# A change to a kernel

A Trainium2 kernel in raw Bass. Each change is traced through the code before it is run; then its result is given, and at the end why.

## The inputs

From the reference program:

~~~python
kernel_name = 'mk_xattn_seq_d1_seqx_r4_48f312'
~~~

The reference program's inputs, by name, type and shape:

~~~text
x: float32 [32, 256, 256]
ctx_1024: float32 [32, 77, 256]
mask_BxSxS2_bk0: bool [32, 256, 77]
L0_xattn_qn_w: float32 [256]
L0_xattn_qn_b: float32 [256]
L0_xattn_cn_w: float32 [256]
L0_xattn_cn_b: float32 [256]
L0_xattn_n2_w: float32 [256]
L0_xattn_n2_b: float32 [256]
L0_xattn_q_w: float32 [256, 256]
L0_xattn_kv_w: float32 [256, 512]
L0_xattn_proj_w: float32 [256, 256]
L0_xattn_proj_b: float32 [256]
L0_xattn_fc1_w: float32 [256, 1024]
L0_xattn_fc1_b: float32 [1024]
L0_xattn_fc2_w: float32 [1024, 256]
L0_xattn_fc2_b: float32 [256]
~~~

## The kernel

This version passes the check below. Parts that the changes do not touch are left out, as marked.

~~~python
import concourse.bass as bass
from concourse import mybir
from contextlib import ExitStack
def xattn_block(nc, x, ctx, maskT, qn_w, qn_b, cn_w, cn_b, n2_w, n2_b, q_w, kv_w, proj_w, proj_b,
                fc1_w, fc1_b, fc2_w, fc2_b, out):
    F32 = mybir.dt.float32
    F32R = mybir.dt.float32r
    ALU = mybir.AluOpType
    ACT = mybir.ActivationFunctionType
    X = mybir.AxisListType.X
    B, N, C = x.shape
    M = ctx.shape[1]
    HID = fc1_w.shape[1]
    H, D = 16, 16
    P = 128
# ... lines 16 to 20 left out
    NB = 2
    PAIRS = B // NB
    TT = NB * N // P
    TB = N // P
    KC = C // P
    HC = HID // P
    G = H * D // P
    TN = TT * P
    MX = M + 1
    STEP, QPART = 8, 3
    MPART = STEP - QPART
    RROWS = M // MPART * STEP + QPART + M % MPART
# ... lines 33 to 35 left out
    RG = 6
    RBANKS = TT * RG // 2
    QUADS = H // 4
    PB = NB * H // 2
    E = 2 * D
    NSLOT = 3
    es = ExitStack()
    with es:
        def sb(name, shape, dt=F32):
            return es.enter_context(nc.sbuf_tensor(name, shape, dt))
        def sem(name):
            return es.enter_context(nc.semaphore(name))
        qw_hi, qw_lo = sb("qw_hi", [P, KC, C], F32R), sb("qw_lo", [P, KC, C], F32R)
        kvw_hi, kvw_lo = sb("kvw_hi", [P, KC, 2 * C], F32R), sb("kvw_lo", [P, KC, 2 * C], F32R)
        pw_hi, pw_lo = sb("pw_hi", [P, G, C], F32R), sb("pw_lo", [P, G, C], F32R)
# ... lines 51 to 53 left out
        bias = sb("bias", [P, 2 * G + HC])
        bv = sb("bv", [MX, C])
        projb = sb("projb", [P, C])
        fc2b = sb("fc2b", [P, C])
        ident = sb("ident", [P, P])
        neg_half = sb("neg_half", [P, TT + NB])
# ... lines 60 to 65 stand in the diff
        mask_u8 = sb("mask_u8", [RROWS, NB, N], maskT.dtype)
        stats = sb("stats", [P, TT + NB, 6])
        moms = sb("moms", [P, TT + NB, 2])
        rstd = sb("rstd", [P, TT + NB])
        stats2 = sb("stats2", [P, TT, 6])
        moms2 = sb("moms2", [P, TT, 2])
        rstd2 = sb("rstd2", [P, TT])
        o_tok = sb("o_tok", [P, 2, G * N // 32, 32])
# ... lines 74 to 76 left out
        cT_hi, cT_lo = sb("cT_hi", [P, KC, NB * MX], F32R), sb("cT_lo", [P, KC, NB * MX], F32R)
        with ExitStack() as before_o:
            q_hi, q_lo = (before_o.enter_context(nc.sbuf_tensor(n, [P, G, TN], F32R)) for n in ("q_hi", "q_lo"))
        oT_hi = [sb(f"oT_hi{b}", [P, G, N], F32R) for b in range(NB)]
        oT_lo = [sb(f"oT_lo{b}", [P, G, N], F32R) for b in range(NB)]
        k_hi, k_lo = sb("k_hi", [P, G, NB, MX], F32R), sb("k_lo", [P, G, NB, MX], F32R)
        QM = sb("QM", [SROWS, H, TN], F32R)
        KM = sb("KM", [SROWS, H, NB, MX], F32R)
        KR = sb("KR", [RROWS, H, NB, MX], F32R)
        V = sb("V", [MX, NB, H, E])
# ... lines 87 to 92 stand in the diff
        o_mix, oT = g_f
        with ExitStack() as before_g:
            def raw(name, k, n):
                return before_g.enter_context(nc.sbuf_tensor(name, [P, k, n], F32))
            raw_w1, raw_w2 = raw("raw_w1", KC, HID), raw("raw_w2", HC, C)
            raw_q, raw_kv, raw_p = raw("raw_q", KC, C), raw("raw_kv", KC, 2 * C), raw("raw_p", G, C)
            pat_m, pat_r = raw("pat_m", D, MPART), raw("pat_r", D, MPART)
            pat_m_cols, pat_r_cols = (t[:].rearrange("p i r -> p (i r)").unsqueeze(1) for t in (pat_m, pat_r))
            count = raw("count", 1, MX)
            bv_in = raw("bv_in", KC, MX)
            fc1b = raw("fc1b", 1, HC)
            vec_rows = before_g.enter_context(nc.sbuf_tensor("vec_rows", [6 * KC + HC, P], F32))
        g_hi, g_lo = sb("g_hi", [P, HC, TN], F32R), sb("g_lo", [P, HC, TN], F32R)
        qd = nc.dram_tensor("qd", [2, H * D, TN], F32, kind="Internal").ap()
        kd = nc.dram_tensor("kd", [2, H * D, NB * MX], F32, kind="Internal").ap()
        sd = nc.dram_tensor("sd", [(H + 1) * TT, P], F32, kind="Internal").ap()
        ST = [es.enter_context(nc.psum_tensor(f"ST{k}", [P, 512], F32)) for k in range(2)]
        F = [es.enter_context(nc.psum_tensor(f"F{k}", [P, 512], F32)) for k in range(2)]
        A = [es.enter_context(nc.psum_tensor(f"A{k}", [P, 512], F32)) for k in range(4)]
        cT_cols = A[2][:, 0:KC * NB * MX].rearrange("p (k n) -> p k n", k=KC)
        k_cols = A[2][:, 0:G * NB * MX].rearrange("p (g n) -> p g n", g=G)
        XT = (A[3], A[1])
        Q = (A[3], F[1])
        VP = A[2]
        RB = (ST[0], ST[1], A[0], A[3])
        PROJ = (A[1], A[2])
        HT = (A[3], A[0])
        SHT = A[1]
        FC1 = (F[0], F[1], A[3], A[0])
        LAST = (A[1], A[2], ST[0], ST[1])
        def max_bank(r):
            return RB[r % 4] if r < 8 else ST[r % 2]
# ... lines 125 to 129 left out
        rows_loaded = sem("rows_loaded")
        vecs_mm = sem("vecs_mm")
        vecs_done = sem("vecs_done")
        bv_in_done = sem("bv_in_done")
        bias_mm = sem("bias_mm")
        w_hi_done = sem("w_hi_done")
# ... lines 136 to 141 stand in the diff
        mask_loaded = sem("mask_loaded")
        mask_max = sem("mask_max")
        mask_qk = sem("mask_qk")
        stats_done = sem("stats_done")
        moms_done = sem("moms_done")
        rstd_step = sem("rstd_step")
# ... lines 148 to 154 left out
        xT_mm = sem("xT_mm")
        xT_hi_done = sem("xT_hi_done")
# ... lines 157 to 161 left out
        q_hi_done = sem("q_hi_done")
        q_lo_done = sem("q_lo_done")
        k_stored = sem("k_stored")
        q_stored = sem("q_stored")
        v_mm = sem("v_mm")
        v_done = sem("v_done")
        qr_loaded = sem("qr_loaded")
        qm_loaded = sem("qm_loaded")
        r_mm = sem("r_mm")
        max_done = sem("max_done")
        shift_done = sem("shift_done")
        shiftT_mm = sem("shiftT_mm")
        shiftT_done = sem("shiftT_done")
        shift_stored = sem("shift_stored")
# ... lines 176 to 196 left out
        gelu_done = sem("gelu_done")
# ... lines 198 to 200 left out
        y_done = sem("y_done")
        y_stored = sem("y_stored")
        QM_LOADS, QR_LOADS, K_STORES, Q_STORES = 6 * 16, 8 * 16, 2 * 16, 4 * 16
        MASK_PARTS = 4
        MAX_PARTS = 3
        def least(n):
            return max(n, 0) if isinstance(n, int) else n
# ... lines 208 to 221 left out
        def gather_k_for_maxima(eng, j):
            eng.wait_ge(k_stored, K_STORES * (j + 1))
            for_max = KR[:].bitcast(F32).rearrange("p h b m -> p h (b m)")
            per_head = kd[0].rearrange("(h d) n -> d h n", d=D)
            for a in range(QPART):
                eng.dma_start(for_max[a::STEP, a:H - 1:3], per_head[:, a:H - 1:3]).then_inc(qr_loaded, 16)
            eng.dma_start(for_max[2::STEP, H - 1:H], per_head[:, H - 1:H]).then_inc(qr_loaded, 16)
        def gather_k_for_scores(eng, j):
            eng.wait_ge(s_mm, PB * j)
            for a, part in enumerate((0, 0, 1)):
                eng.dma_start(KM[a::STEP].bitcast(F32).rearrange("p h b m -> p h (b m)"),
                              kd[part].rearrange("(h d) n -> d h n", d=D)).then_inc(qm_loaded, 16)
        def spread_shift(eng, j):
            eng.wait_ge(shiftT_done, j + 1)
            eng.dma_start(sd, shiftT.bitcast(F32)).then_inc(shift_stored, 16)
            eng.wait_ge(shift_stored, 16 * (j + 1))
            eng.dma_start(QM[SHIFT:ALIVE].bitcast(F32).rearrange("o h (t p) -> o (h t) p", p=P),
                          sd[0:H * TT].unsqueeze(0)).then_inc(shift_loaded, 16)
            eng.dma_start(QM[ALIVE:SROWS].bitcast(F32).rearrange("o h (t p) -> o h t p", p=P),
                          sd[H * TT:].unsqueeze(0).unsqueeze(0).to_broadcast([1, H, TT, P])).then_inc(shift_loaded, 16)
        block = es.enter_context(nc.Block())
        @block.sync
        def _(sp):
            def x_rows(j):
                return x.rearrange("b (t p) c -> p (b t) c", p=P)[:, bass.ts(j, TT), :]
            def load_xa(j):
                if not isinstance(j, int):
                    sp.wait_ge(consts, CONSTS)
                sp.wait_ge(xT_mm, KC * j)
                sp.dma_start(xa[:], x_rows(j)).then_inc(xa_loaded, 16)
            def load_xin(j, par):
                if not isinstance(j, int):
                    sp.wait_ge(consts, CONSTS)
                sp.wait_ge(y_stored, least(32 * (j - 1)))
                sp.dma_start(xin[par][:], x_rows(j)).then_inc(xin_loaded, 16)
            def load_ctx(j):
                if not isinstance(j, int):
                    sp.wait_ge(consts, CONSTS)
                sp.wait_ge(cT_mm, j)
                sp.dma_start(cn[:], ctx.rearrange("b m c -> m b c")[:, bass.ts(j, NB), :]).then_inc(ctx_loaded, 16)
            def load_mask(j):
                if not isinstance(j, int):
                    sp.wait_ge(consts, CONSTS)
                sp.wait_ge(mask_qk, MASK_PARTS * j)
# ... lines 266 to 268 left out
            def store_k(j):
                sp.wait_ge(k_lo_done, G * (j + 1))
                for part, src in enumerate((k_hi, k_lo)):
                    sp.dma_start(kd[part].rearrange("(g p) n -> p g n", p=P),
                                 src[:].bitcast(F32).rearrange("p g b m -> p g (b m)")).then_inc(k_stored, 16)
            def store_q(j, g):
                for part, src, done in ((0, q_hi, q_hi_done), (1, q_lo, q_lo_done)):
                    sp.wait_ge(done, G * j + g + 1)
                    sp.dma_start(qd[part, g * P:(g + 1) * P], src[:, g].bitcast(F32)).then_inc(q_stored, 16)
            def gather_q_for_maxima(j):
                sp.wait_ge(q_stored, Q_STORES * (j + 1))
                per_head = qd[0].rearrange("(h d) n -> d h n", d=D)
                for a in range(QPART):
                    sp.dma_start(QR[a::STEP, 0:RG - 1].bitcast(F32), per_head[:, a:H - 1:3]).then_inc(qr_loaded, 16)
                sp.dma_start(QR[2::STEP, RG - 1:RG].bitcast(F32), per_head[:, H - 1:H]).then_inc(qr_loaded, 16)
            def gather_q_for_scores(j):
                sp.wait_ge(mask_qk, MASK_PARTS * (j + 1))
                for a, part in enumerate((0, 1, 0)):
                    sp.dma_start(QM[a::STEP].bitcast(F32),
                                 qd[part].rearrange("(h d) n -> d h n", d=D)).then_inc(qm_loaded, 16)
            def store(j, par, half):
                sp.wait_ge(consts, CONSTS)
                sp.wait_ge(y_done, 2 * j + half + 1)
                dst = out.rearrange("b (t p) c -> p (b t) c", p=P)
                sp.dma_start(dst[:, bass.ds(j * TT + half * 2, 2), :], xin[par][:, 2 * half:2 * half + 2]).then_inc(y_stored, 16)
            load_ctx(0)
            load_xa(0)
            for dst, src in ((raw_kv, kv_w), (raw_q, q_w)):
                sp.dma_start(dst[:], src.rearrange("(k p) n -> p k n", p=P)).then_inc(qkv_loaded, 16)
            sp.wait_ge(consts, 1)
            load_mask(0)
            for dst, src in ((raw_w1, fc1_w), (raw_w2, fc2_w)):
                sp.dma_start(dst[:], src.rearrange("(k p) n -> p k n", p=P)).then_inc(mlp_loaded, 16)
            for qq in range(2):
                for i in range(4):
                    rows = slice(32 * i + 16 * qq, 32 * i + 16 * qq + 16)
                    sp.dma_start(raw_p[rows], proj_w.rearrange("(q g i d) c -> q i d g c", q=2, g=G, i=4)[qq, i]).then_inc(pw_loaded, 16)
            load_ctx(1)
# ... lines 307 to 317 stand in the diff
                    load_ctx(j + 2)
                    load_xa(j + 2)
                if prep:
                    store_k(j + 1)
                    store_q(j + 1, 0)
                    gather_k_for_maxima(sp, j + 1)
                    store_q(j + 1, 1)
                    gather_q_for_maxima(j + 1)
                    gather_k_for_scores(sp, j + 1)
                if mlp:
                    store(j - 1, 1 - par, 0)
# ... lines 329 to 332 left out
                if mlp:
                    store(j - 1, 1 - par, 1)
                if prep:
                    spread_shift(sp, j + 1)
                    load_xin(j + 1, 1 - par)
            pairs_of(sp, body)
            for t in range(TT):
                sp.wait_ge(y_done, 2 * (PAIRS - 1) + t + 1)
                sp.dma_start(out.rearrange("b (t p) c -> p (b t) c", p=P)[:, (PAIRS - 1) * TT + t:(PAIRS - 1) * TT + t + 1, :],
                             xin[1][:, t:t + 1]).then_inc(y_stored, 16)
            sp.wait_ge(y_stored, 32 * (PAIRS - 1) + 16 * TT)
        @block.gpsimd
        def _(pool):
            pool.memset(mask_u8[:], 0).then_inc(consts, 1)
            pool.memset(ident[:], 0.0).then_inc(consts, 1)
# ... lines 348 to 353 left out
            pool.memset(k_hi[:].bitcast(F32), 0.0).then_inc(consts, 1)
# ... lines 355 to 359 left out
            for pat in (pat_m, pat_r):
                pool.affine_select(out=pat[:], in_=pat[:], compare_op=ALU.not_equal, fill=-BIG, base=-QPART,
                                   pattern=[[-STEP, D], [-1, MPART]], channel_multiplier=1).then_inc(consts, 1)
            pool.affine_select(out=V[:].rearrange("p b h e -> p (b h e)"), in_=V[:].rearrange("p b h e -> p (b h e)"),
                               compare_op=ALU.not_equal, fill=float(M), base=-M,
                               pattern=[[0, NB * H * E]], channel_multiplier=1).then_inc(consts, 1)
            pool.memset(count[:, :, M:MX], float(M)).then_inc(consts, 1)
            pool.wait_ge(consts, 16)
            pool.memset(pat_m_cols[:, 0, M:MX], 0.0).then_inc(consts, 1)
            pool.memset(pat_r_cols[:, 0, M:MX], 0.0).then_inc(consts, 1)
# ... lines 370 to 375 left out
            def rstd_x(j):
# ... lines 377 to 379 left out
                pool.tensor_tensor(rstd[:], moms[:, :, 1], eps[:], ALU.add).then_inc(rstd_step, 1)
# ... lines 381 to 424 left out
        def _(act):
# ... lines 426 to 438 left out
            def mlp_weight_high(n):
                act.wait_ge(mlp_loaded, 2 * 16)
                hi, _, raw, k = mlp_weight_part(n)
                if n < 4:
                    act.activation(hi, raw, ACT.Copy, scale=vecs[:, 4, k:k + 1]).then_inc(w_hi_done, 1)
                else:
                    act.activation(hi, raw, ACT.Copy).then_inc(w_hi_done, 1)
            def k_high(j):
                act.wait_ge(k_mm, j + 1)
                act.wait_ge(k_stored, K_STORES * j)
                for g in range(G):
                    act.activation(k_hi[:, g, :, 0:M], k_cols[:, g].rearrange("p (b m) -> p b m", m=MX)[:, :, 0:M], ACT.Identity,
                                   bias=bias[:, G + g:G + g + 1]).then_inc(k_hi_done, 1)
            def q_high(j, g):
                act.wait_ge(q_mm, G * j + g + 1)
                act.wait_ge(q_stored, Q_STORES * j)
                act.activation(q_hi[:, g], Q[g][:], ACT.Identity, bias=bias[:, g:g + 1]).then_inc(q_hi_done, 1)
            def shift_rows(j):
                act.wait_ge(shiftT_mm, j + 1)
                act.wait_ge(shift_stored, 16 * j)
                act.activation(shiftT, SHT[0:(H + 1) * TT, 0:P], ACT.Copy).then_inc(shiftT_done, 1)
            def exp(j, p):
                quad = p // 2
                act.wait_ge(s_mm, PB * j + p + 1)
                act.wait_ge(pv_mm, least(NB * QUADS * j + quad - NSLOT + 1))
                act.activation(probs[:, quad % NSLOT, 2 * (p % 2):2 * (p % 2) + 2],
                               ST[p % 2][0:MX].rearrange("p (h n) -> p h n", n=N), ACT.Exp, scale=SCALE).then_inc(exp_done, 1)
            def high_o(j, b, nxt):
                act.wait_ge(q_stored, Q_STORES * nxt)
                act.wait_ge(oT_done, NB * j + b + 1)
                act.wait_ge(proj_mm, least(NB * (j - 1) + b + 1))
                act.activation(oT_hi[b][:].rearrange("p g n -> p (g n)"), oT[:], ACT.Copy).then_inc(o_hi_done, 1)
            def mask_for_maxima(j, n):
                act.wait_ge(mask_loaded, 16 * MPART * (j + 1))
                act.wait_ge(r_mm, RBANKS * j)
                groups = slice(n * (RG // MAX_PARTS), (n + 1) * (RG // MAX_PARTS))
                act.activation(QR[:, groups], mask_u8[:].rearrange("p b n -> p (b n)").unsqueeze(1).to_broadcast([RROWS, RG // MAX_PARTS, TN]),
                               ACT.Copy).then_inc(mask_max, 1)
            def mask_for_scores(j):
                act.wait_ge(mask_loaded, 16 * MPART * (j + 1))
                act.wait_ge(s_mm, PB * j)
                for n in range(MASK_PARTS):
                    heads = slice(n * (H // MASK_PARTS), (n + 1) * (H // MASK_PARTS))
                    act.activation(QM[0:RROWS, heads], mask_u8[:].rearrange("p b n -> p (b n)").unsqueeze(1).to_broadcast([RROWS, H // MASK_PARTS, TN]),
# ... lines 483 to 486 left out
            def gelu(j, k):
                act.wait_ge(f1_mm, HC * j + k + 1)
                act.wait_ge(g_lo_done, least(HC * j + max(k - 1, 0)))
                act.wait_ge(o_lo_done, NB * (j + 1))
                b1 = bias[:, 2 * G + k:2 * G + k + 1]
                act.activation(g_f[k % 2][:], FC1[k % 4][:], ACT.Gelu, bias=b1).then_inc(gelu_done, 1)
                if k < HC - 2:
                    act.activation(g_hi[:, k], FC1[k % 4][:], ACT.Gelu, bias=b1).then_inc(g_hi_done, 1)
            act.activation(KM[:].rearrange("p h b m -> p (h b) m"), pat_m_cols[0:SROWS, :, 0:MX].to_broadcast([SROWS, H * NB, MX]),
                           ACT.Copy).then_inc(pat_done, 1)
            for n in range(MAX_PARTS):
                mask_for_maxima(0, n)
            act.wait_ge(setup_done, 2 + 1)
# ... lines 500 to 513 stand in the diff
                    if prep and p in (1, 5, 7):
                        mask_for_maxima(j + 1, (1, 5, 7).index(p))
                    if prep and p == 3:
                        k_high(j + 1)
                    if prep and p == 5:
                        q_high(j + 1, 0)
# ... lines 520 to 528 left out
                act.wait_ge(setup_done, ALL_READY)
# ... lines 530 to 540 left out
        def _(dve):
# ... lines 542 to 558 left out
            def normalise_ctx(j):
                dve.wait_ge(rstd_step, 2 * (j + 1))
                for b in range(NB):
                    dve.tensor_scalar(cn[:, b], cn[:, b], moms[0:M, TT + b, 0:1], rstd[0:M, TT + b:TT + b + 1],
                                      ALU.subtract, ALU.mult).then_inc(cn_done, 1)
            def normalise_x(j):
                dve.wait_ge(rstd_step, 2 * (j + 1))
                for t in range(TT):
                    dve.tensor_scalar(xa[:, t], xa[:, t], moms[:, t, 0:1], rstd[:, t:t + 1],
                                      ALU.subtract, ALU.mult).then_inc(xn_done, 1)
            def cT_split(j):
                dve.wait_ge(cT_mm, j + 1)
                dve.wait_ge(shift_stored, 16 * j)
                per_batch = cT_cols.rearrange("p k (b m) -> p (k b) m", m=MX)
                dve.tensor_reduce(per_batch[:, :, M:MX], per_batch[:, :, 0:M], X, ALU.add).then_inc(c_sum_done, 1)
                dve.wait_ge(c_sum_done, j + 1)
                dve.tensor_copy(cT_hi[:], cT_cols).then_inc(cT_hi_done, 1)
# ... lines 576 to 584 stand in the diff
                for g in range(G):
                    dve.scalar_tensor_tensor(out=k_lo[:, g, :, 0:M], in0=k_cols[:, g].rearrange("p (b m) -> p b m", m=MX)[:, :, 0:M],
                                             scalar=bias[:, G + g:G + g + 1], in1=k_hi[:, g, :, 0:M].bitcast(F32),
                                             op0=ALU.add, op1=ALU.subtract).then_inc(k_lo_done, 1)
            def q_low(j, g):
                dve.wait_ge(q_hi_done, G * j + g + 1)
                dve.scalar_tensor_tensor(out=q_lo[:, g], in0=Q[g][:], scalar=bias[:, g:g + 1],
                                         in1=q_hi[:, g].bitcast(F32), op0=ALU.add, op1=ALU.subtract).then_inc(q_lo_done, 1)
            def v_values(j):
                dve.wait_ge(v_mm, j + 1)
                dve.wait_ge(pv_mm, NB * QUADS * j)
                dve.tensor_tensor(V[:, :, :, 0:D], VP[0:MX].rearrange("p (b h d) -> p b h d", b=NB, d=D),
                                  bv[:].rearrange("p (h d) -> p h d", d=D).unsqueeze(1).to_broadcast([MX, NB, H, D]),
                                  ALU.add).then_inc(v_done, 1)
            def row_max(j, r):
                t, c = divmod(r, RG // 2)
                n = 6 if c < 2 else 4
                dve.wait_ge(shiftT_mm, j)
                dve.wait_ge(r_mm, RBANKS * j + r + 1)
                dve.tensor_reduce(shift[:, 6 * c:6 * c + n, t], max_bank(r)[:, 0:n * MX].rearrange("p (h m) -> p h m", m=MX)[:, :, 0:M],
                                  X, ALU.max).then_inc(max_done, 1)
            def shifts(j):
                dve.wait_ge(max_done, RBANKS * (j + 1))
                dve.tensor_scalar(shift[:, H], shift[:, 0], GONE, None, ALU.is_gt).then_inc(shift_done, 1)
                dve.wait_ge(shift_done, 2 * j + 1)
                dve.tensor_scalar(shift[:, 0:H], shift[:, 0:H], FLOOR, -1.0, ALU.max, ALU.mult).then_inc(shift_done, 1)
            def o_tokens(j, b):
# ... lines 612 to 617 left out
                dve.reciprocal(o_inv[:], o_tok[:, :, :, D:D + 1]).then_inc(o_inv_done, 1)
            def o_columns(j, b):
# ... lines 620 to 622 left out
                dve.tensor_tensor(o_mix[:].rearrange("p (n q d) -> p q n d", q=2, d=D), o_tok[:, :, :, 0:D],
                                  o_inv[:].to_broadcast([P, 2, G * N // 32, D]), ALU.mult).then_inc(o_mix_done, 1)
# ... lines 625 to 627 left out
            def add_x(j, par, half):
# ... lines 629 to 631 left out
                dve.tensor_tensor(rows, PROJ[half][:].rearrange("p (t c) -> p t c", c=C), rows, ALU.add).then_inc(x1_done, 1)
            def h_moments(j, par, half):
                dve.wait_ge(x1_done, 2 * j + half + 1)
                dve.wait_ge(rstd2_step, 4 * j)
                for t in (2 * half, 2 * half + 1):
                    dve.bn_stats(stats2[:, t], xin[par][:, t]).then_inc(stats2_done, 1)
# ... lines 638 to 641 left out
            def h_normalise(j, par, half):
                dve.wait_ge(rstd2_step, 4 * j + 2 * half + 2)
                dve.wait_ge(o_mix_done, NB * (j + 1))
                for t in (2 * half, 2 * half + 1):
                    dve.tensor_scalar(hn[:, t], xin[par][:, t], moms2[:, t, 0:1], rstd2[:, t:t + 1],
                                      ALU.subtract, ALU.mult).then_inc(hn_done, 1)
# ... lines 648 to 650 left out
            def g_high(j, k):
                dve.wait_ge(gelu_done, HC * j + k + 1)
                dve.tensor_copy(g_hi[:, k], g_f[k % 2][:]).then_inc(g_hi_done, 1)
            def g_low(j, k):
                dve.wait_ge(gelu_done, HC * j + k + 1)
                dve.wait_ge(g_hi_done, HC * j + k + 1)
                low(g_lo[:, k], g_f[k % 2][:], g_hi[:, k]).then_inc(g_lo_done, 1)
            def add_x1(j, par, half):
                dve.wait_ge(f2_mm, 2 * j + half + 1)
                dve.wait_ge(x1b_done, j + 1)
                rows = xin[par][:, 2 * half:2 * half + 2]
                dve.tensor_tensor(rows, F[half][:].rearrange("p (t c) -> p t c", c=C), rows, ALU.add).then_inc(y_done, 1)
            def weight_low(lo, raw, hi, nw, k, n):
                dve.wait_ge(w_hi_done, n)
                dve.scalar_tensor_tensor(out=lo, in0=raw, scalar=vecs[:, nw, k:k + 1], in1=hi.bitcast(F32),
                                         op0=ALU.mult, op1=ALU.subtract).then_inc(setup_done, 1)
            def proj_weight_low():
                dve.wait_ge(w_hi_done, 2 * KC + 1)
                low(pw_lo[:], raw_p[:], pw_hi[:]).then_inc(setup_done, 1)
            def mlp_weight_low(n):
                hi, lo, raw, k = mlp_weight_part(n)
                weight_low(lo, raw, hi, 4, k, 2 * KC + 1 + n + 1)
            def fc1_bias_evacuate():
# ... lines 674 to 682 stand in the diff
            normalise_x(0)
            for k in range(KC):
                weight_low(kvw_lo[:, k], raw_kv[:, k], kvw_hi[:, k], 2, k, k + 1)
# ... lines 686 to 721 stand in the diff
                    k_low(j + 1)
                    q_low(j + 1, 0)
                if prep:
                    q_low(j + 1, 1)
                o_tokens(j, 0)
# ... lines 727 to 732 left out
                if mlp:
                    add_x1(j - 1, 1 - par, 0)
                add_x(j, par, 0)
                h_moments(j, par, 0)
                if prep:
                    row_max(j + 1, 0)
                    row_max(j + 1, 1)
                add_x(j, par, 1)
                h_moments(j, par, 1)
                if prep:
                    row_max(j + 1, 2)
                h_normalise(j, par, 0)
                if prep:
                    row_max(j + 1, 3)
                h_normalise(j, par, 1)
# ... lines 748 to 757 stand in the diff
                    shifts(j + 1)
                g_low(j, 0)
                if prep:
                    v_values(j + 1)
                g_low(j, 1)
                if ahead:
                    normalise_ctx(j + 2)
                g_low(j, 2)
                if ahead:
                    normalise_x(j + 2)
# ... lines 768 to 775 left out
            for t in range(TT):
                dve.wait_ge(f2_mm, 2 * (PAIRS - 1) + t + 1)
                dve.tensor_tensor(xin[1][:, t], LAST[t][:, 0:C], xin[1][:, t], ALU.add).then_inc(y_done, 1)
        @block.tensor
        def _(pe):
            def product(dst, terms):
                n = 0
                for (a_hi, a_lo), (b_hi, b_lo) in terms:
                    for a, b in ((a_hi, b_hi), (a_hi, b_lo), (a_lo, b_hi)):
                        last = pe.matmul(dst, a, b, start=(n == 0), stop=(n == 3 * len(terms) - 1))
                        n += 1
                return last
            def cT(j):
                pe.wait_ge(cn_done, NB * (j + 1))
                for k in range(KC):
                    for b in range(NB):
                        last = pe.transpose(cT_cols[:, k, b * MX:b * MX + M], cn[:, b, k * P:(k + 1) * P], ident[0:M, 0:M])
                last.then_inc(cT_mm, 1)
            def xT(j, k):
                pe.wait_ge(xn_done, TT * (j + 1))
                for t in range(TT):
                    last = pe.transpose(XT[k][:, t * P:(t + 1) * P], xa[:, t, k * P:(k + 1) * P], ident[:])
                last.then_inc(xT_mm, 1)
            def k_proj(j):
                pe.wait_ge(cT_lo_done, j + 1)
                for g in range(G):
                    cols = slice(g * P, (g + 1) * P)
                    last = product(k_cols[:, g],
                                   [((kvw_hi[:, k, cols], kvw_lo[:, k, cols]), (cT_hi[:, k], cT_lo[:, k])) for k in range(KC)])
                last.then_inc(k_mm, 1)
            def v_proj(j):
                for b in range(NB):
                    rows = slice(b * MX, (b + 1) * MX)
                    last = product(VP[0:MX, b * C:(b + 1) * C],
                                   [((cT_hi[:, k, rows], cT_lo[:, k, rows]), (kvw_hi[:, k, C:], kvw_lo[:, k, C:])) for k in range(KC)])
                last.then_inc(v_mm, 1)
            def q_proj(j, g):
                pe.wait_ge(xT_lo_done, KC * (j + 1))
                cols = slice(g * P, (g + 1) * P)
                product(Q[g][:], [((qw_hi[:, k, cols], qw_lo[:, k, cols]), (xT_hi[:, k], xT_lo[:, k]))
                                  for k in range(KC)]).then_inc(q_mm, 1)
            def maxima(j, r):
                t, c = divmod(r, RG // 2)
# ... lines 819 to 825 stand in the diff
                elif r >= 4:
                    pe.wait_ge(max_done, RBANKS * j + (r - 3 if r < 10 else r - 1))
                for half in range(2):
                    h = 6 * c + 3 * half
# ... lines 830 to 835 stand in the diff
                pe.transpose(SHT[0:(H + 1) * TT, 0:P], shift[:].rearrange("p h t -> p (h t)"), ident[:]).then_inc(shiftT_mm, 1)
            def scores(j, p):
                b, hp = divmod(p, H // 2)
                if p < 2:
                    pe.wait_ge(mask_qk, MASK_PARTS * (j + 1))
# ... lines 841 to 844 left out
                for i in range(2):
                    h = 2 * hp + i
                    last = pe.matmul(ST[p % 2][0:MX, i * N:(i + 1) * N], KM[:, h, b], QM[:, h, b * N:(b + 1) * N],
                                     start=True, stop=True)
                last.then_inc(s_mm, 1)
            def attend(j, quad):
                b, q = divmod(quad, QUADS)
                qq, g = divmod(q, 2)
                pe.wait_ge(exp_done, PB * j + 2 * quad + 2)
                for i in range(4):
                    last = pe.matmul(A[2 * b + qq][32 * i:32 * (i + 1), g * N:(g + 1) * N], V[:, b, 4 * q + i],
                                     probs[:, quad % NSLOT, i], start=True, stop=True)
                last.then_inc(pv_mm, 1)
            def project(j, b):
                pe.wait_ge(setup_done, QKV_READY + 1)
                pe.wait_ge(o_lo_done, NB * j + b + 1)
                for t in range(TB):
                    tok = slice(t * P, (t + 1) * P)
                    last = product(PROJ[b][:, t * C:(t + 1) * C],
                                   [((oT_hi[b][:, g, tok], oT_lo[b][:, g, tok]), (pw_hi[:, g], pw_lo[:, g])) for g in range(G)])
                last.then_inc(proj_mm, 1)
            def hT(j, k):
                pe.wait_ge(hn_done, TT * (j + 1))
                for t in range(TT):
                    last = pe.transpose(HT[k][:, t * P:(t + 1) * P], hn[:, t, k * P:(k + 1) * P], ident[:])
                last.then_inc(hT_mm, 1)
# ... lines 871 to 876 left out
            def fc2_last(k):
                pe.wait_ge(g_lo_done, HC * (PAIRS - 1) + k + 1)
                for t in range(TT):
                    tok = slice(t * P, (t + 1) * P)
                    dst = LAST[t][:, 0:C]
                    pe.matmul(dst, g_hi[:, k, tok], w2_hi[:, k], start=(k == 0), stop=False)
                    pe.matmul(dst, g_hi[:, k, tok], w2_lo[:, k], start=False, stop=False)
                    last = pe.matmul(dst, g_lo[:, k, tok], w2_hi[:, k], start=False, stop=(k == HC - 1))
                    if k == HC - 1:
                        last.then_inc(f2_mm, 1)
            def fc2(j, t, k):
                if t == 0 and k == 0:
                    pe.wait_ge(g_hi_done, HC * j + 6)
                if t == 0:
                    pe.wait_ge(g_lo_done, HC * j + k + 1)
                tok = slice(t * P, (t + 1) * P)
                dst = F[t // 2][:, (t % 2) * C:(t % 2 + 1) * C]
                pe.matmul(dst, g_hi[:, k, tok], w2_hi[:, k], start=(k == 0), stop=False)
                pe.matmul(dst, g_hi[:, k, tok], w2_lo[:, k], start=False, stop=False)
                last = pe.matmul(dst, g_lo[:, k, tok], w2_hi[:, k], start=False, stop=(k == HC - 1))
                if t % 2 and k == HC - 1:
                    last.then_inc(f2_mm, 1)
            def bias_columns(bank, raw, nb, at, cnt):
                for m in range(cnt):
                    for k in range(KC):
                        last = pe.matmul(bank[:, at + m:at + m + 1], raw[:, k, m * P:(m + 1) * P], vecs[:, nb, k:k + 1],
                                         start=(k == 0), stop=(k == KC - 1))
                return last
            def fc1_bias():
                pe.wait_ge(mlp_loaded, 2 * 16)
                bias_columns(F[0], raw_w1, 5, 2 * G, HC).then_inc(bias_mm, 1)
            def keep_warm(bank, n):
                for _ in range(n):
                    pe.matmul(bank[:], kvw_hi[:, 0, 0:P], kvw_hi[:, 0], start=True, stop=True)
            pe.wait_ge(consts, CONSTS)
            for _ in range(4):
                pe.matmul(A[0][:, 0:P], ident[:], ident[:], start=True, stop=True)
            pe.wait_ge(vecs_loaded, 7 * 16)
            nv = 6 * KC + HC
            pe.transpose(A[1][:, 0:nv], vec_rows[:], ident[0:nv, 0:nv]).then_inc(vecs_mm, 1)
            for _ in range(5):
                pe.matmul(A[0][:, 0:P], ident[:], ident[:], start=True, stop=True)
            pe.wait_ge(vecs_done, 2)
            pe.wait_ge(qkv_loaded, 2 * 16)
# ... lines 921 to 928 stand in the diff
            pe.wait_ge(setup_done, 2 + 1 + 2)
            q_proj(0, 0)
            q_proj(0, 1)
            pe.wait_ge(bv_in_done, KC)
            for k in range(KC):
                last = pe.matmul(ST[0][0:MX, 0:C], bv_in[:, k], raw_kv[:, k, C:],
                                 start=(k == 0), stop=(k == KC - 1))
# ... lines 936 to 963 stand in the diff
                if prep:
                    k_proj(j + 1)
                scores(j, 4)
                scores(j, 5)
                pe.wait_ge(gelu_done, HC * j)
# ... lines 969 to 988 left out
                if mlp and prep:
                    fc2(j - 1, 0, 4)
                if prep:
                    pe.wait_ge(k_lo_done, G * (j + 2))
# ... lines 993 to 996 left out
                if mlp and prep:
                    fc2(j - 1, 0, 5)
                if mlp:
                    fc2(j - 1, 0, 6)
                if prep:
                    pe.wait_ge(q_lo_done, G * (j + 1) + 1)
                attend(j, 6)
                if mlp:
                    fc2(j - 1, 0, 7)
                attend(j, 7)
                if mlp:
# ... lines 1008 to 1014 stand in the diff
                    maxima(j + 1, 1)
                if prep:
                    pe.wait_ge(q_lo_done, G * (j + 2))
                if mlp:
                    fc2(j - 1, 2, 0)
                    fc2(j - 1, 2, 1)
# ... lines 1021 to 1030 stand in the diff
                    pe.wait_ge(max_done, RBANKS * (j + 1) + 8)
                hT(j, 0)
                hT(j, 1)
                if prep:
                    v_proj(j + 1)
                    maxima(j + 1, 8)
# ... lines 1037 to 1045 stand in the diff
                fc1(j, 1)
                for k in range(2, HC):
                    fc1(j, k)
                    if prep and k == 2:
                        shift_transpose(j + 1)
                    if not prep and k >= 3:
# ... lines 1052 to 1056 left out
QKV_READY = 2 + 2 + 2
ALL_READY = QKV_READY + 1 + 4 + 1
# ... lines 1059 to 1080 left out
~~~

## The check

Each version is built for the chip and then run in the instruction-level simulator with its race detector on. The run must end, and the outputs must be finite and agree with the reference within bounds. A version can fail by a data race, a semaphore race, a deadlock, NaN or inf, wrong values, a read of memory that it has not written, or a refusal by the build. The simulator fills memory that was never written with NaN and refuses most reads of bytes that still belong to an earlier tile. The race detector takes semaphore waits and drains, with what follows from them, as order. Queue order serves between TensorE's matmuls and transposes, except in the row-tile case below; on another engine it does not order a compute instruction's write after an earlier compute instruction's read, whatever the distance. It also counts as data races, when nothing orders them, two engines on one PSUM bank and 32-partition quadrant, reads included; two matmuls from different row tiles of one tiling mode into one bank and quadrant; and two Pool instructions in which different Q7 cores both read or both write the same 16 partitions, the cores being counted from each operand's start partition. A wait on an engine's compute instruction covers its earlier compute instructions. Most reads of SBUF or PSUM bytes last written under another tensor's name are refused, padding included.

## Change 1, to the kernel above

~~~diff
--- before.py
+++ after.py
@@ -60,6 +60,7 @@
         eps = sb("eps", [P, TT + NB])
         carrier = sb("carrier", [P, 1])
         warm = sb("warm", [P, 1])
+        own = sb("own", [P, H // G])
         xa = sb("xa", [P, TT, C])
         xin = [sb(f"xin{k}", [P, TT, C]) for k in range(2)]
         cn = sb("cn", [M, NB, C])
@@ -87,6 +88,8 @@
         shift = sb("shift", [P, H + 1, TT])
         shiftT = cT_lo[0:(H + 1) * TT].rearrange("p k n -> p (k n)")[:, 0:P]
         QR = sb("QR", [RROWS, RG, TN], F32R)
+        with ExitStack() as before_probs:
+            k_own = before_probs.enter_context(nc.sbuf_tensor("k_own", [P, G, H // G, NB * MX], F32R))
         probs = sb("probs", [MX, NSLOT, 4, N])
         o_inv = sb("o_inv", [P, 2, G * N // 32, 1])
         g_f = [sb(f"g_f{k}", [P, TN]) for k in range(2)]
@@ -136,6 +139,8 @@
         setup_done = sem("setup_done")
         setup2_done = sem("setup2_done")
         pat_done = sem("pat_done")
+        own_done = sem("own_done")
+        k_own_done = sem("k_own_done")
         xa_loaded = sem("xa_loaded")
         xin_loaded = sem("xin_loaded")
         ctx_loaded = sem("ctx_loaded")
@@ -307,11 +312,13 @@
             load_xa(1)
             store_k(0)
             store_q(0, 0)
+            sp.wait_ge(k_stored, K_STORES)
+            gather_k_for_scores(sp, 0)
             store_q(0, 1)
-            gather_q_for_maxima(0)
-            gather_k_for_scores(sp, 0)
+            sp.wait_ge(q_stored, Q_STORES)
             gather_q_for_scores(0)
             load_mask(1)
+            spread_shift(sp, 0)
             load_xin(0, 0)
             def body(j, par, mlp, prep, ahead):
                 if ahead:
@@ -500,14 +507,13 @@
             k_high(0)
             q_high(0, 0)
             q_high(0, 1)
-            act.wait_ge(pat_done, 2)
-            gather_k_for_maxima(act, 0)
             mask_for_scores(0)
             proj_weight_high()
-            for n in range(8):
+            for n in range(2):
                 mlp_weight_high(n)
             shift_rows(0)
-            spread_shift(act, 0)
+            for n in range(2, 8):
+                mlp_weight_high(n)
             def body(j, par, mlp, prep, ahead):
                 for p in range(PB):
                     exp(j, p)
@@ -576,9 +582,10 @@
                 dve.wait_ge(cT_hi_done, j + 1)
                 low(cT_lo[:], cT_cols, cT_hi[:]).then_inc(cT_lo_done, 1)
             def xT_split(j, k):
-                dve.wait_ge(xT_mm, KC * j + k + 1)
+                n = KC * j + KC - k
+                dve.wait_ge(xT_mm, n)
                 dve.tensor_copy(xT_hi[:, k], XT[k][:]).then_inc(xT_hi_done, 1)
-                dve.wait_ge(xT_hi_done, KC * j + k + 1)
+                dve.wait_ge(xT_hi_done, n)
                 low(xT_lo[:, k], XT[k][:], xT_hi[:, k]).then_inc(xT_lo_done, 1)
             def k_low(j):
                 dve.wait_ge(k_hi_done, G * (j + 1))
@@ -674,9 +681,11 @@
                 dve.wait_ge(bias_mm, 3)
                 dve.tensor_tensor(bias[:, 2 * G:], F[0][:, 2 * G:2 * G + HC], fc1b[:, 0], ALU.add).then_inc(setup_done, 1)
             dve.wait_ge(consts, CONSTS)
+            dve.tensor_reduce(own[:], ident[:].rearrange("p (h d) -> p h d", d=D), X, ALU.add).then_inc(own_done, 1)
             ln_stats(0)
             ln_moments(0)
             dve.wait_ge(vecs_mm, 1)
+            dve.tensor_copy(KR[:].rearrange("p h b m -> p (h b) m"), pat_r_cols[0:RROWS, :, 0:MX].to_broadcast([RROWS, H * NB, MX])).then_inc(pat_done, 1)
             dve.tensor_copy(vecs[:].rearrange("p v k -> p (v k)"), A[1][:, 0:6 * KC]).then_inc(vecs_done, 1)
             dve.tensor_copy(fc1b[:, 0], A[1][:, 6 * KC:6 * KC + HC]).then_inc(vecs_done, 1)
             normalise_ctx(0)
@@ -686,36 +695,41 @@
             dve.wait_ge(bias_mm, 1)
             dve.tensor_copy(bias[:, 0:2 * G], ST[1][:, 0:2 * G]).then_inc(setup_done, 1)
             cT_split(0)
-            xT_split(0, 0)
+            xT_split(0, 1)
             for k in range(KC):
                 weight_low(qw_lo[:, k], raw_q[:, k], qw_hi[:, k], 0, k, KC + k + 1)
-            xT_split(0, 1)
+            xT_split(0, 0)
             for k in range(KC):
                 dve.tensor_scalar(bv_in[:, k], count[:, 0], vecs[:, 3, k:k + 1], None, ALU.mult).then_inc(bv_in_done, 1)
             k_low(0)
-            dve.tensor_copy(KR[:].rearrange("p h b m -> p (h b) m"), pat_r_cols[0:RROWS, :, 0:MX].to_broadcast([RROWS, H * NB, MX])).then_inc(pat_done, 1)
+            dve.wait_ge(own_done, 1)
+            for g in range(G):
+                dve.tensor_tensor(k_own[:, g], k_hi[:, g].bitcast(F32).rearrange("p b m -> p (b m)").unsqueeze(1).to_broadcast([P, H // G, NB * MX]),
+                                  own[:].unsqueeze(2).to_broadcast([P, H // G, NB * MX]), ALU.mult).then_inc(k_own_done, 1)
             q_low(0, 0)
             q_low(0, 1)
             dve.wait_ge(bias_mm, 2)
             dve.tensor_copy(bv[:], ST[0][0:MX, 0:C]).then_inc(setup_done, 1)
             dve.wait_ge(setup_done, QKV_READY)
             v_values(0)
+            for r in range(RBANKS):
+                row_max(0, r)
+            shifts(0)
             ln_stats(1)
             ln_moments(1)
             proj_weight_low()
-            for n in range(4):
+            for n in range(2):
+                mlp_weight_low(n)
+            normalise_ctx(1)
+            normalise_x(1)
+            for n in range(2, 4):
                 mlp_weight_low(n)
             fc1_bias_evacuate()
-            for r in range(RBANKS):
-                row_max(0, r)
-            shifts(0)
-            normalise_ctx(1)
-            normalise_x(1)
             def body(j, par, mlp, prep, ahead):
                 if prep:
                     cT_split(j + 1)
+                    xT_split(j + 1, 1)
                     xT_split(j + 1, 0)
-                    xT_split(j + 1, 1)
                 if mlp:
                     g_low(j - 1, HC - 1)
                 if prep:
@@ -748,10 +762,12 @@
                 if prep:
                     for r in range(4, 8):
                         row_max(j + 1, r)
-                if mlp:
+                if mlp and prep:
                     add_x1(j - 1, 1 - par, 1)
                 hT_low(j, 0)
                 hT_low(j, 1)
+                if not prep:
+                    add_x1(j - 1, 1 - par, 1)
                 if prep:
                     for r in range(8, RBANKS):
                         row_max(j + 1, r)
@@ -819,7 +835,7 @@
                 b = t // TB
                 tok = slice(t * P, (t + 1) * P)
                 if r == 0:
-                    pe.wait_ge(qr_loaded, QR_LOADS * (j + 1))
+                    pe.wait_ge(qr_loaded, QR_LOADS * j)
                     pe.wait_ge(mask_max, MAX_PARTS * (j + 1))
                 if r == 0:
                     pe.wait_ge(max_done, RBANKS * j)
@@ -830,6 +846,26 @@
                     n = min(3, H - h)
                     last = pe.matmul(max_bank(r)[:, 3 * half * MX:(3 * half + n) * MX].rearrange("p (h m) -> p h m", m=MX),
                                      QR[:, 2 * c + half, tok], KR[:, h:h + n, b], start=True, stop=True)
+                last.then_inc(r_mm, 1)
+            def first_maxima(r):
+                t, c = divmod(r, RG // 2)
+                b = t // TB
+                tok = slice(t * P, (t + 1) * P)
+                if r == 0:
+                    pe.wait_ge(q_hi_done, G)
+                    pe.wait_ge(k_own_done, G)
+                    pe.wait_ge(pat_done, 2)
+                    pe.wait_ge(mask_max, MAX_PARTS)
+                elif r >= 4:
+                    pe.wait_ge(max_done, r - 3 if r < 10 else r - 1)
+                h = 6 * c
+                while h < min(6 * c + 6, H):
+                    n = min(3 - h % 3, H // G - h % (H // G), H - h)
+                    dst = max_bank(r)[:, (h - 6 * c) * MX:(h - 6 * c + n) * MX].rearrange("p (h m) -> p h m", m=MX)
+                    g, own_h = divmod(h, H // G)
+                    pe.matmul(dst, q_hi[:, g, tok], k_own[:, g, own_h:own_h + n, b * MX:(b + 1) * MX], start=True, stop=False)
+                    last = pe.matmul(dst, QR[:, 0, tok], KR[:, h:h + n, b], start=False, stop=True)
+                    h += n
                 last.then_inc(r_mm, 1)
             def shift_transpose(j):
                 pe.wait_ge(shift_done, 2 * (j + 1))
@@ -921,8 +957,8 @@
             bias_columns(ST[1], raw_q, 1, 0, G)
             bias_columns(ST[1], raw_kv, 3, G, G).then_inc(bias_mm, 1)
             cT(0)
+            xT(0, 1)
             xT(0, 0)
-            xT(0, 1)
             pe.wait_ge(cT_lo_done, 1)
             pe.wait_ge(setup_done, 2 + 1)
             k_proj(0)
@@ -936,28 +972,31 @@
             last.then_inc(bias_mm, 1)
             pe.wait_ge(k_lo_done, G)
             v_proj(0)
-            fc1_bias()
             pe.wait_ge(setup_done, QKV_READY)
             for r in range(RBANKS):
-                maxima(0, r)
+                first_maxima(r)
+            keep_warm(F[1], 2)
             shift_transpose(0)
-            pe.wait_ge(setup_done, ALL_READY)
-            pe.wait_ge(shift_stored, 16)
-            keep_warm(F[0], 8)
+            fc1_bias()
+            keep_warm(F[1], 8)
             def body(j, par, mlp, prep, ahead):
                 pe.wait_ge(hT_lo_done, KC * j)
+                pe.wait_ge(v_done, j + 1)
+                if prep:
+                    cT(j + 1)
+                    pe.wait_ge(shiftT_done, j + 1)
+                    xT(j + 1, 1)
+                    pe.wait_ge(gelu_done, least(HC * j - 1))
+                    xT(j + 1, 0)
+                early = 3 if prep else HC - 2
+                ahead_of_scores = 0 if prep else 3
+                if mlp:
+                    for k in range(ahead_of_scores):
+                        fc2(j - 1, 0, k)
                 scores(j, 0)
                 scores(j, 1)
-                pe.wait_ge(v_done, j + 1)
-                if prep:
-                    cT(j + 1)
-                    pe.wait_ge(gelu_done, least(HC * j - 1))
-                    xT(j + 1, 0)
-                    pe.wait_ge(shiftT_done, j + 1)
-                    xT(j + 1, 1)
-                early = 3 if prep else HC - 2
                 if mlp:
-                    for k in range(early):
+                    for k in range(ahead_of_scores, early):
                         fc2(j - 1, 0, k)
                 scores(j, 2)
                 scores(j, 3)
@@ -1008,7 +1047,7 @@
                     for k in range(HC):
                         fc2(j - 1, 1, k)
                 else:
-                    keep_warm(F[0], 8)
+                    keep_warm(F[1], 8)
                 project(j, 0)
                 if prep:
                     maxima(j + 1, 0)
@@ -1021,10 +1060,10 @@
                 project(j, 1)
                 for t in (2, 3):
                     for k in range(HC):
-                        if mlp and 4 * t + k // 2 > 8:
+                        if mlp and 4 * t + k // 2 > 8 and (prep or t < 3 or k < HC - 4):
                             fc2(j - 1, t, k)
                         if not mlp and k % 2:
-                            keep_warm(F[0], 1)
+                            keep_warm(F[1], 1)
                         if prep and k % 2 and 4 * t + k // 2 < 14:
                             maxima(j + 1, 4 * t + k // 2 - 6)
                 if prep:
@@ -1037,9 +1076,14 @@
                     maxima(j + 1, 9)
                 pe.wait_ge(setup_done, ALL_READY)
                 pe.wait_ge(setup2_done, 4)
-                pe.wait_ge(y_done, 2 * j)
+                if not prep:
+                    for k in range(HC - 4, HC):
+                        fc2(j - 1, 3, k)
+                pe.wait_ge(y_done, 2 * j if prep else 2 * j - 1)
                 pe.wait_ge(hT_lo_done, KC * (j + 1))
                 fc1(j, 0)
+                if not prep:
+                    pe.wait_ge(y_done, 2 * j)
                 if prep:
                     maxima(j + 1, 10)
                     maxima(j + 1, 11)
~~~

### Trace

1. Hunks in order.
- `own` [P, 8] is new. `k_own` is allocated and released just before `probs`. Semaphores `own_done` and `k_own_done` are new.
- SP prologue: the maxima gathers go, score gathers are reordered, and `spread_shift(sp, 0)` is added.
- ACT prologue: its gather and spread go, and `shift_rows(0)` moves between the MLP weights.
- `xT_split` counts for the order k=1, 0. DVE prologue: `own`, early KR fill, `k_own`, and `row_max`/`shifts` moved up.
- `add_x1` half 1 moves in the last body.
- `maxima` waits `QR_LOADS * j`. `first_maxima` is new.
- PE: xT order, `fc1_bias` after the shift transpose, `keep_warm` on F[1], transposes before scores, and four fc2 steps deferred in the last body.

2. Sizes. TT = 4 gives N = 256 and TN = 512. `D*MPART` = 80 must cover MX, and 16 rows per `a::8` need RROWS ≥ 123, so M lies in 75..79. `k_own` is 2·8·2·MX·4 = 128·MX, at most 10240 bytes. `probs` is 3·4·256·4 = 12288 bytes, so only `probs` overlays it. Net growth is the 32 bytes of `own`.

3. Does `exp(0,0)` overwrite `k_own` while the PE reads it? It waits `s_mm >= 1`, set by `scores(0,0)`, which follows every `first_maxima` on the PE. The matmuls waited on `k_own_done >= 2`. Both accesses are ordered before the first write of `probs`, and `attend` reads only bytes written as `probs`.

4. `own` sums 16 identity columns, so own[p,h] = 1 when p//16 == h. DVE waits CONSTS first. `k_own` reads `k_hi` after `k_low(0)` waited `k_hi_done >= 2`, and column M was zeroed by Pool under the same name. The F32R output is written by an arithmetic instruction from SBUF inputs. Legal and initialised.

5. `first_maxima` loops. c=0: h=0 n=3, h=3 n=3. c=1: h=6 n=2, h=8 n=1, h=9 n=3. c=2: h=12 n=3, h=15 n=1. All heads appear once at offsets matching `row_max`. Each region gets start=True, then start=False before the next region. The Trainium skill's PSUM page says the next start clears the bank's bits but not data, so finished regions survive.

6. The second term reads `QR[:, 0]`, holding the mask without q rows. Rows 0..2 mod 8 of `mask_u8` come from `memset(mask_u8, 0)`. The load lines are left out, but the count `16 * MPART` fits five mask residues. In `pat_r` the fill falls at p = 3+8d+r with r ≤ 4, so KR is zero in the q rows. The sum is q_hi·k_hi plus mask.

7. Banks of `first_maxima`: ST0, ST1, A0, A3 twice, then ST0 and ST1. r=4 needs max_done 1, r=8 needs 5, r=9 needs 6, r=10 needs 9, r=11 needs 10. For r<4, ST0 held the bv product and A3 held Q[0]. `setup_done >= 6` comes with the bv copy, after `q_low(0,0)` and `q_low(0,1)`; q_low in turn waited on ACT. Those readers are finished.

8. xT order. `xT(0,1)` makes xT_mm 1 and `xT(0,0)` makes 2. `n = KC*j + KC - k` is 1 for k=1 and 2 for k=0. In the body, A1 is guarded by `shiftT_done >= j+1`, and A3 by `gelu_done >= 8j-1`, which covers k=6 in FC1[2]. For j=0, A3's `row_max` reads precede the `shift_done` wait. Counts agree.

9. Could the removed ACT gather leave KR or KM unordered? `pat_done >= 2` is now on the PE. `gather_k_for_scores(sp,0)` follows `k_lo_done`, hence `k_hi_done`, hence the earlier ACT copy into KM. KR's first gather for pair 1 follows `k_proj(1)`, later on the PE than `first_maxima`. `qr_loaded` for pair 1 is 8·16 = `QR_LOADS*1`. SP explicitly waits `k_stored` 32 and `q_stored` 64 before the DRAM reads.

10. New readers of `q_hi` and `k_hi`: `q_high(1,g)` waits q_mm beyond the first maxima, and `k_high(1)` waits `k_mm >= 2`, after `k_own_done`. `oT_hi` overlays q storage. Its writer waits `oT_done`, which derives from attend output, so those PE reads are past.

11. Deadlock in the prologue? After `q_low(0,1)` DVE reaches `row_max(0,r)` past only `v_mm` and `bias_mm` 2 from other engines. PE needs ACT's masks and q_high, both before ACT waits `shiftT_mm`. After `shifts(0)` PE transposes, then runs `fc1_bias`. DVE evacuates after the normalisations, whose loads SP issued before `store_k(0)`. SP's `load_mask(1)` needs `mask_qk` 4, produced before `shift_rows`. `cT_split(1)` gets `shift_stored` 16 from SP before SP enters the body. No cycle.

12. Removed PE waits `ALL_READY` and `shift_stored`: `fc1(0,0)` overwrites F0 only after the body's `ALL_READY`, and `project` keeps `QKV_READY + 1`. `shiftT` over `cT_lo` is guarded by `cT_split`. The QM shift-row wait in `scores` is in left-out lines and untouched.

13. Does body 0's `keep_warm(F[1], 8)` hit Q[1] while DVE reads it? The explicit `q_lo_done >= G*(j+2)` comes after `project(j, 0)`, and `q_proj(1,1)` must be earlier, in left-out lines. The printed wait before `attend(j,6)` covers only Q[0]. A possible chain is: `attend(j,7)` waits exp_done 16; if `high_o(j,0,…)` stands inside ACT's exp loop, its `q_stored` and `oT_done` waits imply `q_low(1,1)`. ACT lines 520 to 528 are left out, so the printed lines neither close nor prove this. The nine unseen lines precede the gelu stage and have room for such a call.

14. Other F[1] warmers: the prologue ones follow QKV_READY, and those in t=2,3 follow the full q_lo wait. Both ordered.

15. Last body. The t=3 loop issues k=0..3, the deferred loop k=4..7, so each step runs once and f2_mm fires at k=7. From the PE, `hT_low` needs nothing later than hT, issued before. `add_x1` half 1 then runs. `fc1(j,0)` on F0 waits `2j-1`, the half-0 add; `fc1(j,1)` on F1 follows `2j`. Early fc2 k=0..2 keeps its g_hi and g_lo waits, satisfied by the previous bodies of ACT and DVE. No circular wait arises.

16. Weighing. The arithmetic, aliases, counts and deferred accumulation close. The riskiest access is body 0's F[1] warmer before `q_lo_done >= 4`; the closest printed closing line is `attend`'s `exp_done` wait, and it closes only through the unseen place of `high_o`. No certain failure appears, so the forecast is a pass, with a data race as the main alternative.

Verdict before the run: it passes the check (chance of passing: 69 in 100).

### Result

The version failed with a data race.

~~~text
PsumBankConflict: PSUM bank conflict (core 0): PE WRITE(F1) and the earlier DVE READ(F1) both use PSUM bank 3, partitions 0-31, and nothing orders them: the earlier instruction is DVE instruction #95 and engine PE is only synchronized with DVE instructions through #94.
Prior Instruction I-1956 : DVE TensorScalarPtr wait:S[q_hi_done]>=4 out=[dt.float32r@q_lo_set+512:[[1024, 128], [1, 512]]] in=[dt.float32@F1_set:[[512, 128], [1, 512]], dt.float32@bias_set+1:[[12, 128], [1, 1]], dt.float32@q_hi_set+512:[[1024, 128], [1, 512]]] op0=AluOpType.add reverse0=False op1=AluOpType.subtract reverse1=False apply_transpose=False is_tensor_scalar_addr=False is_scalar_tensor_tensor=True is_tensor_tensor_scan=False negate_second_output=False  update:S[q_lo_done]++1
Current Instruction I-3453 :  PE Matmult out=[dt.float32@F1_set:[[512, 128], [1, 512]]] in=[dt.float32r@kvw_hi_set:[[1024, 128], [1, 512]], dt.float32r@kvw_hi_set:[[1024, 128], [1, 128]]] start_tensor_calc=True stop_tensor_calc=True tile_size=(128, 128) tile_position=(0, 0) 
~~~

## Trying a fix

Step 13 names this race: PE I-3453 is body 0's `keep_warm(F[1], 8)`, and DVE #95, waiting `q_hi_done` >= 4, is `q_low(1, 1)`. `q_lo_done` >= 3 covers only #94. `F[0]` needs only the bias evacuation, earlier on DVE.

~~~diff
--- before.py
+++ after.py
@@ -1048,5 +1048,5 @@
                         fc2(j - 1, 1, k)
                 else:
-                    keep_warm(F[1], 8)
+                    keep_warm(F[0], 8)
                 project(j, 0)
                 if prep:
~~~

Before this warmer the PE waits `q_lo_done` >= 3, set by `q_low(1, 0)`, which DVE issues after `fc1_bias_evacuate()`, so the last printed reader of F0 is ordered. No count or allocation changes. The prologue warmers follow `q_low(0, 1)`, and those in t = 2, 3 follow `q_lo_done` >= 4, so they keep F1. The main risk is a later fault in the deferred last-body steps, which this one may have hidden. Chance of passing: 88 in 100.

The patched version passed the check.

The run confirms that ordering now suffices for the moved warmer; it was not run on a chip. The patch cures the fault, since the warmer no longer writes the bank that `q_low(1, 1)` reads. That no left-out line reads `F[0]` unordered with this warmer is not seen in print; the passing run bears it out. It gives up only this one move to `F[1]` and adds no wait. The other `F[1]` warmers stay as changed, and the printed code shows no other place to mend.

## Why change 1 failed

PE may overwrite a PSUM bank only when waits, direct or through other engines, put the write after another engine's last read of the same quadrants of it; here that read is DVE's. The bank rule is shared by the check and the Trainium skill's PSUM page; the code's semaphore counts decide the rest. Before the change this slot warmed `F[0]`, after `pe.wait_ge(setup_done, ALL_READY)` had covered the bias evacuation.

That page says a TensorE write and a VectorE read at once in one bank and quadrant raise `PSUM_COLLISION` and can return wrong data. Even without a collision, an early overwrite would spoil `q_lo`. A chip can therefore be harmed (not run).

The trace in hindsight. Step 13 found the pair and computed that the wait before `attend(j,6)` covers only `Q[0]`. It then set against this a supposed chain through `high_o` and `exp_done`, which no printed line established, and step 16 built the pass on it. The message shows that no such order reached PE.

The printed code gave the better evidence. In the same slot the `mlp` branch runs `fc2(j - 1, 1, k)`, whose destination `F[t // 2]` is `F[0]`. The first fc2 steps into `F[1]`, `fc2(j - 1, 2, 0)` onward, stand after `pe.wait_ge(q_lo_done, G * (j + 2))`. The change put an `F[1]` write ahead of the wait that frees that bank.

Step 14 holds by the printed waits: the prologue warmers follow `QKV_READY`, whose sixth increment comes after `q_low(0, 1)` on DVE, and the t = 2, 3 warmers follow the count of 4. The patched version keeps those on `F[1]` and passes.

To carry over. When a dummy matmul moves to another PSUM bank, find that bank's last reader in each body and check that waits, direct or through a chain seen in the code, put that read before the write; compare where the branch doing real work first writes the same bank.
